# A change to a kernel

A Trainium2 kernel in raw Bass. Each change is traced through the code before it is run; then its result is given, and at the end why.

## The inputs

From the reference program:

~~~python
kernel_name = 'mk_xattn_ffn_d1_seqx_r8_4ef74f'
~~~

The reference program's inputs, by name, type and shape:

~~~text
x: float32 [32, 128, 128]
ctx_1024: float32 [32, 128, 128]
mask_BxS2_bf1: bool [32, 128]
L0_xattn_Wq: float32 [128, 128]
L0_xattn_Wkv: float32 [256, 128]
L0_xattn_Wc: float32 [128, 128]
L0_ffn_router_w: float32 [8, 128]
L0_ffn_w1: float32 [8, 512, 128]
L0_ffn_b1: float32 [8, 512]
L0_ffn_w2: float32 [8, 128, 512]
L0_ffn_b2: float32 [8, 128]
~~~

## The kernel

This version passes the check below. Parts that the changes do not touch are left out, as marked.

~~~python
import math
from contextlib import ExitStack
import concourse.bass as bass
from concourse import mybir
F32 = mybir.dt.float32
BF16 = mybir.dt.bfloat16
U8 = mybir.dt.uint8
I32 = mybir.dt.int32
U32 = mybir.dt.uint32
ALU = mybir.AluOpType
ACT = mybir.ActivationFunctionType
AX = mybir.AxisListType
P = 128
BATCH, SEQ, D = 32, 128, 128
HEADS = 16
HD = D // HEADS
PAIRS = HEADS // 2
GB = 4
GROUPS = BATCH // GB
GT = GB * SEQ
EPS = 1e-5
EXPERTS, FF = 8, 512
# ... lines 23 to 33 left out
UNITS = HEADS // 4
LAG = 3
LAST_SLOT = BATCH + LAG + 1
ROUND = BATCH // GB
# ... lines 38 to 63 stand in the diff
XT_AT = GB + 1
PROJ = P
GAP_STEP = 13
PICKED_STEP = 12
RANKS_STEP = 14
ROUTE_STEPS = 20
# ... lines 70 to 76 stand in the diff
    for _ in range(3):
        bits = np.array(rest, np.float32).view(np.uint32)
        top = np.array((int(bits) & 0xFFFF0000), np.uint32).view(np.float32)
        parts.append(float(top))
        rest = np.float32(rest - top)
    return parts
def xattn_ffn(nc, x, ctx_t, mask, mask_t, wq_t, wkv_t, wc_t, router_t, w1_t, b1, w2_t, b2, out):
    stack = ExitStack()
    with stack:
        def sb(name, shape, dt=F32):
            return stack.enter_context(nc.sbuf_tensor(name, shape, dt))
# ... lines 88 to 94 left out
        x_t = sb("x_t", [P, GT])
        mask_rows8 = sb("mask_rows8", [GROUPS, GT], U8)
        mask_rows = sb("mask_rows", [GROUPS, GT], BF16)
# ... lines 98 to 135 left out
        shift_t = [sb(f"shift_t{i}", [2 * 4 * PAIRS, SEQ], BF16) for i in range(2)]
        probs = [sb(f"probs{i}", [P, HEADS * SEQ]) for i in range(2)]
        key_terms, query_terms = (t[0:GROUPS, :].bitcast(BF16)[:, 0:SLOTS * GT].rearrange("g (s t) -> g s t", s=SLOTS)
# ... lines 139 to 143 left out
        attn_t = sb("attn_t", [P, 2, SEQ])
        y = sb("y", [P, HEADS, HD])
        y_t = sb("y_t", [P, SEQ])
# ... lines 147 to 150 left out
        b2_sb = sb("b2_sb", [P, EXPERTS * D])
        wait_taker = sb("wait_taker", [P, 1])
        iota_i = sb("iota_i", [P, EXPERTS], I32)
# ... lines 154 to 160 stand in the diff
        masked, tmp8 = ([sb(f"{name}{i}", [P, GB, EXPERTS]) for i in range(RR)] for name in ("masked", "tmp8"))
        chosen = [sb(f"chosen{i}", [P, TOPK, GB, EXPERTS]) for i in range(RR)]
        top = [[sb(f"top{k}_{i}", [P, GB]) for i in range(RR)] for k in range(TOPK)]
        index, gap, scaled_gap, ratio = ([sb(f"{name}{i}", [P, GB]) for i in range(RR)] for name in ("index", "gap", "scaled_gap", "ratio"))
        row_f = [sb(f"row_f{i}", [P, TOPK, GB]) for i in range(RR)]
        row_i = [sb(f"row_i{i}", [P, TOPK, GB], U32) for i in range(RR)]
        picked = sb("picked", [P, BATCH, EXPERTS], BF16)
        round_sum = sb("round_sum", [P, EXPERTS])
        carry = sb("carry", [P, ROUND + 1, EXPERTS], BF16)
        iota8, first_row, last_row = (sb(name, [P, EXPERTS]) for name in ("iota8", "first_row", "last_row"))
        last_row_i = sb("last_row_i", [1, EXPERTS], I32)
        pad_row = sb("pad_row", [P, ROW])
        y_out = [sb(f"y_out{i}", [P, D]) for i in range(TRING)]
        def carve(region):
            at = [0]
            def take(words):
                at[0] += words
                assert at[0] <= region.shape[1], (at[0], region.shape)
                return region[:, at[0] - words:at[0]]
            return take
        take = carve(stacks[:])
# ... lines 182 to 191 stand in the diff
        steps_at = lone(2 * EXPERTS)
        tiles_of = lone(2 * EXPERTS)
# ... lines 194 to 200 stand in the diff
        hidden = [flat[i][:, P + FF:P + 2 * FF] for i in range(2)]
        y_sum = [flat[i][:, P + 2 * FF:2 * P + 2 * FF] for i in range(2)]
        smax = [ps(f"smax{i}", [P, 4, SEQ]) for i in range(2)]
        sexp = [ps(f"sexp{i}", [P, 4, SEQ]) for i in range(2)]
        prep = ps("prep", [P, GT])
        tail = ps("tail", [P, GT])
        heads = ps("heads", [P, GT])
        feed = ps("feed", [P, GT])
# ... lines 209 to 214 stand in the diff
        down_ps = [sexp[i][:].rearrange("p i q -> p (i q)")[:, 0:D] for i in range(2)]
        xg_ps = [prep[:, 0:P], heads[:, 0:P]]
        key_terms_d = nc.dram_tensor("key_terms_d", [GROUPS, 2, SLOTS, GT], BF16, kind="Internal").ap()
        query_terms_d = nc.dram_tensor("query_terms_d", [GROUPS, 2, SLOTS, GT], BF16, kind="Internal").ap()
        mask_d = nc.dram_tensor("mask_d", [GROUPS, GT], BF16, kind="Internal").ap()
        dispatch_d = nc.dram_tensor("dispatch_d", [EXPERTS * REGION + P, ROW], F32, kind="Internal").ap()
        result_d = nc.dram_tensor("result_d", [TOPK * TOKENS, D], F32, kind="Internal").ap()
# ... lines 222 to 247 left out
        iotas_made = sem("iotas_made")
# ... lines 249 to 271 left out
        v_copied = sem("v_copied")
# ... lines 273 to 277 left out
        sexp_done = sem("sexp_done")
# ... lines 279 to 323 left out
        found_loaded = [sem(f"found_loaded{i}") for i in range(GROUPS)]
# ... lines 325 to 328 left out
        LN_PARTS = ((0, GB), (GB, 2 * GB), (2 * GB, 3 * GB), (3 * GB, 4 * GB), (4 * GB, BATCH))
# ... lines 330 to 338 left out
        def routed(eng, r, n):
            eng.wait_ge(route_steps[r % RR], ROUTE_STEPS * (r // RR) + n)
        def batches(r):
            return slice(GB * r, GB * (r + 1))
        def rows_gone(eng, r):
            eng.wait_ge(rows_sent[r % RR], 16 * TOPK * GB * (r // RR + 1))
        def feeding(s, lag):
            g, off = divmod(s + lag, GB)
            return g if off == 0 and 2 <= g < GROUPS else None
        def turning(s):
            g, off = divmod(s - XT_AT, GB)
            return g if off == 0 and 0 <= g < GROUPS else None
        def routing(s, lag):
            r, off = divmod(s - ROUTE_AT - lag, GB)
# ... lines 353 to 366 left out
        def _(sp):
# ... lines 368 to 370 left out
            def load_kmask(g):
                to, of = (kmask8[g], mask) if g < 2 else (kmask[g % RING], mask_d)
                sp.dma_start(to[:], of[g:g + 1, :].to_broadcast([P, GT])).then_inc(ctx_loaded[g % RING], 16)
            def load_ctx(g):
                sp.dma_start(ctx_sb[g % RING][:], ctx_t[:, g * GT:(g + 1) * GT]).then_inc(ctx_loaded[g % RING], 16)
                load_kmask(g)
            def load_terms(g):
                if g >= RING:
                    sp.wait_ge(sexp_done, UNITS * GB * (g - RING + 1))
                if g:
                    sp.wait_ge(terms_loaded, 32 * g)
                for tile, terms in ((kstack[g % RING], key_terms_d), (qstack[g % RING], query_terms_d)):
                    src = terms[g].rearrange("h s t -> (h s) t").rearrange("s (o t) -> s o t", o=1)
                    sp.dma_start(tile[SIDE::SLOTS], src.to_broadcast([2 * SLOTS, PAIRS, GT])).then_inc(terms_loaded, 16)
# ... lines 385 to 394 left out
            def load_shift(n):
                sp.wait_ge(shift_copied, n + 1)
                rows = qstack[n // GB % RING][SIDE::2 * SLOTS]
                sp.dma_start(rows[:, :, n % GB * SEQ:(n % GB + 1) * SEQ], shift_t[n % 2][:]).then_inc(shift_loaded[n % 2], 16)
# ... lines 399 to 421 left out
            sp.dma_start(zero_to, no_rows[:].rearrange("p (o c) -> p o c", o=1).to_broadcast([2 * SLOTS, zero_to.shape[1], GT])).then_inc(
# ... lines 423 to 468 left out
            sp.wait_ge(table_steps, FIRST_STEPS)
            experts = table_values(mybir.EngineType.SP, expert_of, 0, EXPERTS - 1)
# ... lines 471 to 477 stand in the diff
                if t == PADS_AT:
                    sp.wait_ge(table_steps, PADS_STEP)
                    pads = nc.values_load_multi_w_load_instructions(last_row_i[0:1, 0:EXPERTS], engines=(mybir.EngineType.SP,), min_val=0,
                                                                    max_val=EXPERTS * REGION - P,
                                                                    skip_runtime_bounds_check_because="counts of at most TOKENS rows bound it")[1]
                if PADS_AT <= t < PADS_AT + EXPERTS:
                    store_pad(pads[t - PADS_AT])
                if t == FIRST:
                    sp.wait_ge(table_steps, TABLE_STEPS)
                    for r in range(ROUND - RR, ROUND):
# ... lines 488 to 490 left out
                if t and bulk_at(t):
                    experts = table_values(mybir.EngineType.SP, expert_of, t, EXPERTS - 1)
# ... lines 493 to 502 left out
            for r in range(TRING):
                sp.wait_ge(y_sent[r], 16 * ((TILES - 1 - r) // TRING + 1))
# ... lines 505 to 510 left out
            sp.wait_ge(out_stored, 16 * GROUPS)
        @block.gpsimd
        def _(pool):
# ... lines 514 to 517 left out
            for m, fill in ((ident, 1.0), (centre, 1.0 - 1.0 / D), (ident_b, 1.0)):
                nc.gpsimd.affine_select(out=m[:], in_=m[:], compare_op=ALU.not_equal, fill=fill, base=0,
                                        pattern=[[-1, P]], channel_multiplier=1).then_inc(ident_made, 1)
# ... lines 521 to 530 left out
            def query_scale(part):
                first, end = LN_PARTS[part]
                pool.wait_ge(ln_var, part + 1)
                nc.gpsimd.tensor_tensor(rstd[:, first:end], var_eps[:, first:end],
                                        minus_half[:].to_broadcast([P, end - first]), ALU.pow).then_inc(ln_rstd, 1)
# ... lines 536 to 549 left out
            def split_shift(n):
# ... lines 551 to 553 left out
                pool.wait_ge(max_taken, UNITS * (n + 1))
# ... lines 555 to 571 left out
            def constants():
                nc.gpsimd.iota(iota_i[:], [[1, EXPERTS]], base=EXPERTS, channel_multiplier=0).then_inc(iotas_made, 1)
# ... lines 574 to 580 stand in the diff
                nc.gpsimd.affine_select(out=before[:], in_=before[:], compare_op=ALU.is_gt, fill=0.0, base=0,
                                        pattern=[[1, P]], channel_multiplier=-1).then_inc(ranks_set, 1)
                pool.wait_ge(iotas_made, 5)
# ... lines 584 to 591 left out
            def place_rows(r):
                if r >= RR:
                    rows_gone(pool, r - RR)
                for k in range(TOPK):
                    nc.gpsimd.tensor_copy(rows_out[r % RR][:, :, k, D + 1].bitcast(I32), place_i[:, k, batches(r)]).then_inc(rows_placed, 1)
# ... lines 597 to 600 left out
            def scale_gap(r):
                routed(pool, r, GAP_STEP)
                pool.wait_ge(ln2_rstd, r + 1)
                nc.gpsimd.tensor_tensor(scaled_gap[r % RR][:], gap[r % RR][:], rstd2[:, batches(r)], ALU.mult).then_inc(gap_scaled, 1)
            def share_ratio(r):
                pool.wait_ge(gap_scaled, r + 1)
                nc.gpsimd.tensor_tensor(ratio[r % RR][:], euler[:].to_broadcast([P, GB]), scaled_gap[r % RR][:], ALU.pow).then_inc(ratio_done, 1)
            def send_ready(r):
                routed(pool, r, ROUTE_STEPS)
                pool.wait_ge(rows_placed, TOPK * (r + 1))
# ... lines 611 to 617 left out
            def pace(s, u):
                if s < BATCH:
                    pool.wait_ge(max_taken, UNITS * s + u)
                elif s - LAG < BATCH:
                    pool.wait_ge(exp_done, UNITS * (s - LAG) + u)
            sent = [0] * ROUND
            def send_next(r):
                if sent[r] == 0:
                    send_ready(r)
                send_row(r, sent[r])
                sent[r] += 1
            for s in range(LAST_SLOT + 1):
# ... lines 630 to 653 left out
                if r is not None:
                    place_rows(r)
# ... lines 656 to 686 stand in the diff
                if not first:
                    pool.wait_ge(wait_taken, t)
                pool.wait_ge(y_gated, t + 1)
                nc.gpsimd.tensor_tensor(wait_taker[:], zero[:], zero[:], ALU.add).then_inc(wait_taken, 1)
                nc.gpsimd.indirect_dma_start(
                    out=result_d, out_offset=bass.IndirectOffsetOnAxis(ap=xg[r][:, D + 1:D + 2].bitcast(U32), axis=0),
                    in_=y_out[r][:], in_offset=None, bounds_check=TOPK * TOKENS - 1,
                    oob_is_err=False).then_inc(y_sent[r], 16)
            for t in range(TILES):
                store_tile(t, t % TRING, t == 0)
                between(t)
            assert all(sent[r] == TOPK * GB for r in range(ROUND))
        @block.scalar
        def _(act):
            act.dma_start(ctx_sb[0][:], ctx_t[:, 0:GT]).then_inc(ctx_loaded[0], 16)
# ... lines 702 to 705 left out
            zero_to = stacks[SLOTS - 1::SLOTS, 0:2 * SW].rearrange("p (o c) -> p o c", c=GT)
            act.dma_start(zero_to, no_rows[:].rearrange("p (o c) -> p o c", o=1).to_broadcast([2 * SLOTS, zero_to.shape[1], GT])).then_inc(
# ... lines 708 to 731 left out
            def copy_v(g):
# ... lines 733 to 736 left out
                nc.scalar.activation(values_at[g % 2][:, :, :, 0:HD],
                                     feed[:].rearrange("p (x h d) -> p x h d", h=2, d=HD), ACT.Copy).then_inc(v_copied, 1)
# ... lines 739 to 750 left out
            def copy_attn(n):
# ... lines 752 to 754 left out
                nc.scalar.activation(attn_t[:].rearrange("p c q -> p (c q)"), tail[:, 0:2 * SEQ], ACT.Copy).then_inc(attn_copied, 1)
            def exp(n, u):
                m, hp = u // 2, 1 - u % 2
                act.wait_ge(sexp_done, UNITS * n + u + 1)
# ... lines 759 to 762 left out
            def copy_yt(n):
# ... lines 764 to 766 left out
                nc.scalar.activation(y_t[:], prep[:, 0:SEQ], ACT.Copy).then_inc(yt_copied, 1)
# ... lines 768 to 778 left out
            def share_ratio(r):
                act.wait_ge(gap_scaled, r + 1)
                nc.scalar.activation(ratio[r % RR][:], scaled_gap[r % RR][:], ACT.Exp).then_inc(ratio_done, 1)
# ... lines 782 to 797 left out
            for s in range(LAST_SLOT + 1):
# ... lines 799 to 838 left out
                if g is not None:
                    split_q(g, feed)
# ... lines 841 to 847 stand in the diff
                if 0 <= p < BATCH:
                    residual(p)
# ... lines 850 to 865 left out
            def load_found(t):
                g, k = divmod(t - FOUND_AT, TOPK)
                if k == 0 and g == 0:
                    for r in range(TRING):
                        act.wait_ge(y_sent[r], 16 * ((OLD_TILES - 1 - r) // TRING + 1))
# ... lines 871 to 885 left out
        def _(pe):
# ... lines 887 to 915 left out
            def scores(m, e, u):
                if m is not None and UNITS * m + u >= 2:
                    pe.wait_ge(max_taken, UNITS * m + u - 1)
                if e is not None and UNITS * e + u >= 2:
                    pe.wait_ge(exp_done, UNITS * e + u - 1)
# ... lines 921 to 927 left out
                if e is not None:
                    last_exp.then_inc(sexp_done, 1)
# ... lines 930 to 936 left out
            def attend(n):
                pe.wait_ge(exp_done, UNITS * (n + 1))
                pe.wait_ge(v_copied, n // GB + 1)
# ... lines 940 to 961 left out
            def turn_y(n):
# ... lines 963 to 965 left out
                nc.tensor.transpose(prep[:, 0:SEQ], y[:].rearrange("p h d -> p (h d)"), ident[:]).then_inc(yt_done, 1)
# ... lines 967 to 1003 left out
            for s in range(LAST_SLOT + 1):
# ... lines 1005 to 1014 left out
                if g is not None:
                    pe.wait_ge(v_copied, g - 1)
# ... lines 1017 to 1023 left out
                if r is not None:
                    if r == 0:
                        pe.wait_ge(ranks_set, 2)
# ... lines 1027 to 1034 stand in the diff
                        pe.wait_ge(k_split, 6)
                    attend(a)
                if 0 < s <= BATCH:
# ... lines 1038 to 1046 left out
                if s % GB == 1 and s // GB < GROUPS:
                    g = s // GB
                    pe.wait_ge(q_split, 4 * min(g + 1, GROUPS - 1) + 2)
                    if g == 0:
                        pe.wait_ge(k_split, 2)
# ... lines 1052 to 1060 stand in the diff
                if s == 3:
                    route_outputs()
                scores(m, e, 3)
# ... lines 1064 to 1071 left out
            def turn_tile(t, i, r, first=False):
                pe.wait_ge(xg_loaded[r], ring_count(t, r))
                if not first:
# ... lines 1075 to 1085 left out
            def down(t, i, e):
# ... lines 1087 to 1089 left out
                for c in range(FC):
                    last = nc.tensor.matmul(down_ps[i], hidden[i][:, c * P:(c + 1) * P],
                                            w2_sb[:].rearrange("p e c d -> p (e c d)")[:, bass.ds(e * FF + c * D, D)],
# ... lines 1093 to 1103 stand in the diff
            pe.wait_ge(w2_loaded, 16 * EXPERTS)
            turn_tile(0, 0, 0, True)
            experts = table_values(mybir.EngineType.PE, expert_of, 0, EXPERTS - 1)
            for t in range(TILES):
                up(t, t % 2)
                if t + 1 < TILES:
# ... lines 1110 to 1112 left out
                if t == FIRST:
                    pe.wait_ge(table_steps, TABLE_STEPS)
                if t and bulk_at(t):
                    experts = table_values(mybir.EngineType.PE, expert_of, t, EXPERTS - 1)
                between(t)
            down(TILES - 1, (TILES - 1) % 2, experts[in_bulk(TILES - 1)])
        @block.vector
        def _(dve):
# ... lines 1121 to 1125 left out
            def row_stats(first, end):
                for n in range(first, end):
                    nc.vector.bn_stats(stats[:, n, :], xs[:, n, :]).then_inc(ln_stats, 1)
            def row_moments(part):
# ... lines 1130 to 1132 left out
                nc.vector.tensor_tensor(moment_sum[:, at], stats[:, at, 2], stats[:, at, 5], ALU.add).then_inc(ln_moments, 1)
# ... lines 1134 to 1136 left out
                nc.vector.tensor_scalar(moment_sum[:, at], moment_sum[:, at], 1.0 / D, EPS,
                                        ALU.mult, ALU.add).then_inc(ln_moments, 1)
                dve.wait_ge(ln_moments, 4 * part + 4)
                nc.vector.tensor_tensor(var_eps[:, at], moment_sum[:, at], diff_sq[:, at], ALU.add).then_inc(ln_var, 1)
# ... lines 1141 to 1143 left out
            def take_max(n, u):
                m, hp = u // 2, u % 2
                dve.wait_ge(smax_done, UNITS * n + u + 1)
# ... lines 1147 to 1161 left out
            def row_stats2(n):
                dve.wait_ge(resid_done, n + 1)
                nc.vector.bn_stats(stats2[:, n, :], xs[:, n, :]).then_inc(ln2_stats, 1)
            def row_moments2(n):
                dve.wait_ge(ln2_stats, n + 1)
                nc.vector.bn_aggr(moments2[:, n, :], stats2[:, n, :]).then_inc(ln2_moments, 1)
            def row_var2(r):
                at = batches(r)
                dve.wait_ge(ln2_moments, at.stop)
                nc.vector.tensor_scalar(moments2[:, at, 0], moments2[:, at, 0], -1.0, None, ALU.mult).then_inc(ln2_minus, 1)
                nc.vector.tensor_scalar(var_eps2[:, at], moments2[:, at, 1], EPS, None, ALU.add).then_inc(ln2_var, 1)
# ... lines 1173 to 1176 left out
            def top_of(r, k):
                i, src = r % RR, (logits[:, batches(r), :], masked[r % RR][:])[k]
                if k:
                    routed(dve, r, 6)
                else:
                    dve.wait_ge(resid_done, GB * (r + 1))
                nc.vector.tensor_reduce(top[k][i][:], src, AX.X, ALU.max).then_inc(route_steps[i], 1)
            def mark_equal(r, k):
                i, src = r % RR, (logits[:, batches(r), :], masked[r % RR][:])[k]
                routed(dve, r, (1, 7)[k])
                nc.vector.tensor_tensor(tmp8[i][:], src, wide(top[k], r), ALU.is_equal).then_inc(route_steps[i], 1)
            def mark_number(r, k):
                i = r % RR
                routed(dve, r, (2, 8)[k])
                nc.vector.scalar_tensor_tensor(out=tmp8[i][:], in0=tmp8[i][:], scalar=-float(EXPERTS), in1=ids(),
                                               op0=ALU.mult, op1=ALU.add).then_inc(route_steps[i], 1)
            def first_number(r, k):
                i = r % RR
                routed(dve, r, (3, 9)[k])
                nc.vector.tensor_reduce(index[i][:], tmp8[i][:], AX.X, ALU.min).then_inc(route_steps[i], 1)
            def choose(r, k):
                i = r % RR
                routed(dve, r, (4, 10)[k])
                nc.vector.scalar_tensor_tensor(out=chosen[i][:, k], in0=ids(), scalar=-float(EXPERTS), in1=wide(index, r),
                                               op0=ALU.add, op1=ALU.is_equal).then_inc(route_steps[i], 1)
            def mask_first(r):
                i = r % RR
                routed(dve, r, 5)
                nc.vector.scalar_tensor_tensor(out=masked[i][:], in0=chosen[i][:, 0], scalar=-3.0e38, in1=logits[:, batches(r), :],
                                               op0=ALU.mult, op1=ALU.add).then_inc(route_steps[i], 1)
            def pick(r):
                routed(dve, r, PICKED_STEP - 1)
                nc.vector.tensor_tensor(picked[:, batches(r), :], chosen[r % RR][:, 0], chosen[r % RR][:, 1],
                                        ALU.add).then_inc(route_steps[r % RR], 1)
            def top_gap(r):
                routed(dve, r, 7)
                nc.vector.tensor_tensor(gap[r % RR][:], top[1][r % RR][:], top[0][r % RR][:], ALU.subtract).then_inc(route_steps[r % RR], 1)
            def sum_round(r):
                routed(dve, r, PICKED_STEP)
                nc.vector.tensor_reduce(round_sum[:], picked[:, batches(r), :].rearrange("p b e -> p e b"), AX.X,
                                        ALU.add).then_inc(summed, 1)
            def carry_on(r):
                dve.wait_ge(summed, r + 1)
                if r:
                    dve.wait_ge(carried, r)
                nc.vector.tensor_tensor(carry[:, r + 1, :], carry[:, r, :], round_sum[:], ALU.add).then_inc(carried, 1)
            def row_ranks(r):
                i = r % RR
                dve.wait_ge(ranks_done, r + 1)
                nc.vector.tensor_tensor(tmp8[i][:], rank_ps[r].rearrange("p (b e) -> p b e", b=GB),
                                        first_row[:].rearrange("p (o e) -> p o e", o=1).to_broadcast([P, GB, EXPERTS]),
                                        ALU.add).then_inc(route_steps[i], 1)
# ... lines 1229 to 1234 left out
            def row_numbers(r):
                i = r % RR
                routed(dve, r, RANKS_STEP + 1)
                nc.vector.tensor_reduce(row_f[i][:].rearrange("p k b -> p (k b)"), chosen[i][:].rearrange("p k b e -> p (k b) e"), AX.X,
                                        ALU.add).then_inc(route_steps[i], 1)
# ... lines 1240 to 1243 left out
            def share_sum(r):
                i = r % RR
                dve.wait_ge(ratio_done, r + 1)
                nc.vector.tensor_scalar(index[i][:], ratio[i][:], 1.0, None, ALU.add).then_inc(route_steps[i], 1)
# ... lines 1248 to 1296 left out
            def link(ins):
                table[0] += 1
                ins.then_inc(table_steps, 1)
                dve.wait_ge(table_steps, table[0])
            def spread(t, n):
                return t.rearrange("p (e o) -> p e o", o=1).to_broadcast([1, t.shape[1], n])
            def by_tile(t, n):
                return t.rearrange("p (o e) -> p o e", o=1).to_broadcast([1, n, t.shape[1]])
            def first(t):
                return t[:, 0:FIRST * EXPERTS].rearrange("p (t e) -> p t e", e=EXPERTS)
            def rest(t):
                return t[:, 0:REST * 2 * EXPERTS].rearrange("p (t e) -> p t e", e=2 * EXPERTS)
            def hop(n, by, width):
                a, b = ends[n % 2], ends[(n + 1) % 2]
                link(nc.vector.tensor_copy(b[:, 0:by], a[:, 0:by]))
                link(nc.vector.tensor_tensor(b[:, by:width], a[:, by:width], a[:, 0:width - by], ALU.add))
            def table_first(part):
                whole = floor_ceil[:, :, 1]
                if part == 0:
                    dve.wait_ge(total_done, 1)
                    link(nc.vector.tensor_copy(count, first_total_ps[0:1, :]))
                    link(nc.vector.tensor_tensor(over.rearrange("p e k j -> p e (k j)"), spread(count, 2 * TOKENS // P),
                                                 by_tile(tile_lim, EXPERTS), ALU.is_gt))
                    link(nc.vector.tensor_reduce(floor_ceil, over, AX.X, ALU.add))
                    link(nc.vector.tensor_copy(ends[0][:, 0:EXPERTS], whole))
                    hop(0, 1, EXPERTS)
                if part == 1:
                    hop(1, 2, EXPERTS)
                    hop(2, 4, EXPERTS)
                    link(nc.vector.tensor_tensor(earlier, ends[1][:, 0:EXPERTS], whole, ALU.subtract))
                    link(nc.vector.tensor_scalar(earlier, earlier, -1.0, float(FIRST), ALU.mult, ALU.add))
# ... lines 1328 to 1339 stand in the diff
                m, a, p = s, s - LAG - 1, s - LAG - 2
                if m < BATCH:
                    take_max(m, 0)
                if s == 0:
                    split_rest(1, heads, qrest, qpart, q_split)
                if s == 7:
                    dve.wait_ge(iotas_made, 5)
                    const(nc.vector.tensor_copy(first_row[:], first_row_i[:]))
                    const(nc.vector.tensor_copy(iota8[:], iota_i[:]))
                    const(nc.vector.memset(carry[:, 0, :], 0.0))
                    const(nc.vector.memset(pad_row[:], 0.0))
# ... lines 1351 to 1357 stand in the diff
                if r is not None:
                    mark_number(r, 1)
                r = routing(s, 1)
                if r is not None:
                    choose(r, 0)
# ... lines 1363 to 1365 left out
                if 0 <= p - 1 < BATCH:
                    row_stats2(p - 1)
                r = routing(s, 0)
                if r is not None:
                    top_of(r, 0)
                r = routing(s, 2)
                if r is not None:
                    first_number(r, 1)
                if m < BATCH:
                    take_max(m, 1)
                if late:
# ... lines 1377 to 1406 left out
                if r is not None:
                    pick(r)
                    top_gap(r)
# ... lines 1410 to 1414 left out
                if late:
                    share_second(routing(s, 4))
                r = routing(s, 0)
                if r is not None:
                    first_number(r, 0)
                r = routing(s, 2)
                if r is not None:
                    sum_round(r)
# ... lines 1423 to 1428 left out
                if r is not None:
                    carry_on(r)
# ... lines 1431 to 1447 stand in the diff
                    row_moments(3)
                if s in (5, 6, 7):
                    if s == 5:
                        dve.wait_ge(x_loaded[4], 16)
# ... lines 1452 to 1492 stand in the diff
                for b in range(GB):
                    n = GB * r + b
                    nc.vector.tensor_scalar(rows_out[r % RR][:, b, 0, 0:D], xs[:, n, :], rstd2[:, n:n + 1], offset[:, n:n + 1],
                                            ALU.mult, ALU.add).then_inc(rows_normed, 1)
            def table_second(part):
                if part == 0:
                    dve.wait_ge(total_done, 2)
                    link(nc.vector.tensor_tensor(last_row[:], total_ps, first_row[:], ALU.add))
# ... lines 1501 to 1543 stand in the diff
            def add_found(g):
                part = slice(GB * g, GB * (g + 1))
                dve.wait_ge(found_loaded[g], 32)
                for k in range(TOPK):
                    nc.vector.tensor_tensor(xs[:, part, :], xs[:, part, :], found[k][:, part, :], ALU.add).then_inc(found_added, 1)
                    if not k:
                        dve.wait_ge(found_added, 2 * g + 1)
            def add_bias(t, i, e):
# ... lines 1552 to 1555 left out
                nc.vector.tensor_tensor(biased[i].rearrange("p (c t) -> p c t", c=FC),
                                        up_ps[i].rearrange("p (c t) -> p c t", c=FC), bias, ALU.add).then_inc(bias_added, 1)
            def sum_y(t, i, e):
                dve.wait_ge(down_done, t + 1)
# ... lines 1560 to 1566 stand in the diff
                before_e = experts[in_bulk(t - 1)] if t else None
                if t and bulk_at(t):
                    experts = table_values(mybir.EngineType.DVE, expert_of, t, EXPERTS - 1)
# ... lines 1570 to 1573 left out
                g, off = divmod(t - FOUND_AT - 2 * TOPK, TOPK)
                if off == 0 and 0 <= g < FIRST_GROUPS - 1:
                    add_found(g)
            sum_y(TILES - 1, (TILES - 1) % 2, experts[in_bulk(TILES - 1)])
            for g in range(FIRST_GROUPS - 1, GROUPS):
# ... lines 1579 to 1613 left out
~~~

## The check

Each version is built for the chip and then run in the instruction-level simulator with its race detector on. The run must end, and the outputs must be finite and agree with the reference within bounds. A version can fail by a data race, a semaphore race, a deadlock, NaN or inf, wrong values, a read of memory that it has not written, or a refusal by the build. The simulator fills memory that was never written with NaN and refuses most reads of bytes that still belong to an earlier tile. The race detector takes semaphore waits and drains, with what follows from them, as order. Queue order serves between TensorE's matmuls and transposes, except in the row-tile case below; on another engine it does not order a compute instruction's write after an earlier compute instruction's read, whatever the distance. It also counts as data races, when nothing orders them, two engines on one PSUM bank and 32-partition quadrant, reads included; two matmuls from different row tiles of one tiling mode into one bank and quadrant; and two Pool instructions in which different Q7 cores both read or both write the same 16 partitions, the cores being counted from each operand's start partition. A wait on an engine's compute instruction covers its earlier compute instructions. Most reads of SBUF or PSUM bytes last written under another tensor's name are refused, padding included.

## Change 1, to the kernel above

~~~diff
--- before.py
+++ after.py
@@ -38,26 +38,30 @@
 RR = 3
 ROUTE_AT = 2 * GB + 1
 SENDS = {1: 1, 2: 2, 3: 3, 4: 2}
-SENDS_LAST = {0: 3, 1: 3, 2: 2}
 RING = 3
 TOKENS = BATCH * SEQ
 TOPK = 2
 REGION = TOKENS + P
 ROW = D + 2
 TILES = TOKENS * TOPK // P + EXPERTS - 1
-FIRST_ROUNDS = 6
-FIRST_BATCHES = FIRST_ROUNDS * GB
-FIRST = FIRST_BATCHES * SEQ * TOPK // P - EXPERTS
+FIRST_ROUNDS = 5
+OLD_ROUNDS = 6
+OLD_BATCHES = OLD_ROUNDS * GB
+FIRST = FIRST_ROUNDS * GB * SEQ * TOPK // P - EXPERTS
 REST = TILES - FIRST
-OLD_TILES = FIRST + EXPERTS + 7
-FIRST_GROUPS = FIRST_BATCHES // GB
+MOST = -(-max(FIRST, REST) // 8) * 8
+TABLE = -(-TILES // 8) * 8
+OLD_TILES = OLD_BATCHES * SEQ * TOPK // P + EXPERTS - 1
+FIRST_GROUPS = OLD_BATCHES // GB
 FOUND_AT = OLD_TILES + 3
 TRING = 12
 WRING = 6
 AHEAD = 2
 BULK = 8
-PADS_AT = 24
-LAST_SENDS_AT = 8
+PADS_AT = 16
+SENDS_BEFORE = 2
+LAST_SENDS_AT = 9
+TABLE_AT = 8
 DROPPED = 2 * TOKENS + 1
 VW = 16
 WIDE = D + EXPERTS
@@ -70,7 +74,7 @@
 PAD_CONSTS = 5
 FIRST_STEPS = 20
 PADS_STEP = FIRST_STEPS + 2
-TABLE_STEPS = FIRST_STEPS + 30
+TABLE_STEPS = FIRST_STEPS + 33
 def bf16_parts(value):
     import numpy as np
     rest, parts = np.float32(value), []
@@ -154,7 +158,7 @@
         place_i = sb("place_i", [P, TOPK, BATCH], I32)
         first_row_i = sb("first_row_i", [P, EXPERTS], I32)
         tile_lim_i = sb("tile_lim_i", [1, 2 * TOKENS // P], I32)
-        tile_no_i = sb("tile_no_i", [1, FIRST], I32)
+        tile_no_i = sb("tile_no_i", [1, MOST], I32)
         before = sb("before", [P, P], BF16)
         ones_b = sb("ones_b", [P, P], BF16)
         rows_out = [sb(f"rows_out{i}", [P, GB, TOPK, ROW]) for i in range(RR)]
@@ -182,10 +186,10 @@
         found = [take(BATCH * D).rearrange("p (b d) -> p b d", b=BATCH) for _ in range(TOPK)]
         assert 2 * BATCH * D == 4 * SW
         xg = [take(ROW) for _ in range(TRING)]
-        lone = carve(take(2 * TOKENS // P + FIRST + 2 * TILES + 8 * EXPERTS + 2 * EXPERTS * (TOKENS // P) + 12 * EXPERTS + 1
-                          + 2 * max(FIRST * EXPERTS, REST * 2 * EXPERTS) + 2 * FIRST)[0:1])
-        tile_lim, tile_no = lone(2 * TOKENS // P), lone(FIRST)
-        expert_of, start_of = (lone(TILES).bitcast(I32) for _ in range(2))
+        lone = carve(take(2 * TOKENS // P + MOST + 2 * TABLE + 8 * EXPERTS + 2 * EXPERTS * (TOKENS // P) + 12 * EXPERTS + 1
+                          + 2 * max(FIRST * EXPERTS, REST * 2 * EXPERTS) + 2 * MOST)[0:1])
+        tile_lim, tile_no = lone(2 * TOKENS // P), lone(MOST)
+        expert_of, start_of = (lone(TABLE)[:, 0:TILES].bitcast(I32) for _ in range(2))
         count, done, earlier, ceil_new = (lone(EXPERTS) for _ in range(4))
         floor_ceil = lone(2 * EXPERTS).rearrange("p (e k) -> p e k", k=2)
         ends = [lone(2 * EXPERTS) for _ in range(2)]
@@ -194,7 +198,7 @@
         first_at = lone(2 * EXPERTS + 1)
         over = lone(2 * EXPERTS * (TOKENS // P)).rearrange("p (e k j) -> p e k j", e=EXPERTS, k=2)
         passed, passed2 = (lone(max(FIRST * EXPERTS, REST * 2 * EXPERTS)) for _ in range(2))
-        expert_f, start_f = lone(FIRST), lone(FIRST)
+        expert_f, start_f = lone(MOST), lone(MOST)
         flat = [probs[i][:] for i in range(2)]
         xg_t = [flat[i][:, 0:P] for i in range(2)]
         biased = [flat[i][:, P:P + FF] for i in range(2)]
@@ -209,6 +213,7 @@
         shift_ps = prep[:].bitcast(BF16)[0:2 * 4 * PAIRS, 6 * SEQ:7 * SEQ]
         heads_ps = heads[:, 0:2 * SEQ].rearrange("p (h c) -> p h c", c=VW)
         first_total_ps, total_ps = feed[:, GT - EXPERTS:GT], tail[:, GT - EXPERTS:GT]
+        old_total_ps = tail[:, GT - 2 * EXPERTS:GT - EXPERTS]
         rank_ps = [(tail if r == ROUND - 1 else feed)[:, 0:GB * EXPERTS] for r in range(ROUND)]
         proj_ps = prep[:, PROJ:PROJ + WIDE]
         up_ps = [smax[i][:].rearrange("p i q -> p (i q)") for i in range(2)]
@@ -471,7 +476,7 @@
             starts = table_values(mybir.EngineType.SP, start_of, 0, EXPERTS * REGION)
             for t in range(AHEAD):
                 load_w1(t, t, experts[t])
-            sp.wait_ge(sexp_done, UNITS * FIRST_BATCHES)
+            sp.wait_ge(sexp_done, UNITS * OLD_BATCHES)
             for r in range(FIRST_ROUNDS - RR, FIRST_ROUNDS):
                 rows_gone(sp, r)
             for t in range(TILES):
@@ -574,7 +579,7 @@
                 nc.gpsimd.iota(place_i[:], [[TOKENS, TOPK], [1, BATCH]], base=0, channel_multiplier=BATCH).then_inc(iotas_made, 1)
                 nc.gpsimd.iota(first_row_i[:], [[REGION, EXPERTS]], base=0, channel_multiplier=0).then_inc(iotas_made, 1)
                 nc.gpsimd.iota(tile_lim_i[:], [[P - 1, 2], [P, TOKENS // P]], base=0, channel_multiplier=0).then_inc(iotas_made, 1)
-                nc.gpsimd.iota(tile_no_i[:], [[1, FIRST]], base=0, channel_multiplier=0).then_inc(iotas_made, 1)
+                nc.gpsimd.iota(tile_no_i[:], [[1, MOST]], base=0, channel_multiplier=0).then_inc(iotas_made, 1)
                 nc.gpsimd.memset(ones_b[:], 1.0).then_inc(ranks_set, 1)
                 nc.gpsimd.memset(before[:], 1.0).then_inc(before_set, 1)
                 pool.wait_ge(before_set, 1)
@@ -656,31 +661,31 @@
                 r = routing(s, 3)
                 if r is not None:
                     scale_gap(r)
-                    if r >= FIRST_ROUNDS:
+                    if r >= OLD_ROUNDS:
                         share_ratio(r)
                 n = 0
                 for lag, count in SENDS.items():
                     r = routing(s, 3 + lag)
-                    if r is not None and r < FIRST_ROUNDS - 1:
+                    if r is not None and r < OLD_ROUNDS:
                         for _ in range(count):
                             n += 1
                             if n > 1:
                                 pace(s, n)
                             send_next(r)
-                if s - LAST_SLOT + len(SENDS_LAST) > 0:
-                    for _ in range(SENDS_LAST[s - LAST_SLOT + len(SENDS_LAST) - 1]):
-                        send_next(FIRST_ROUNDS - 1)
                 r = routing(s, 3)
                 if r is not None:
                     copy_rows(r)
-            for _ in range(TOPK * GB):
-                send_next(FIRST_ROUNDS)
+            for _ in range(SENDS_BEFORE):
+                send_next(ROUND - 2)
             row_scale(ROUND - 1)
             place_rows(ROUND - 1)
-            scale_gap(ROUND - 1)
-            share_ratio(ROUND - 1)
             def between(t):
-                n, off = divmod(t - LAST_SENDS_AT, 3)
+                if t < TOPK * GB - SENDS_BEFORE:
+                    send_next(ROUND - 2)
+                if t == 3:
+                    scale_gap(ROUND - 1)
+                    share_ratio(ROUND - 1)
+                n, off = divmod(t - LAST_SENDS_AT, 2)
                 if off == 0 and 0 <= n < TOPK * GB:
                     send_next(ROUND - 1)
             def store_tile(t, r, first=False):
@@ -841,7 +846,7 @@
                 if s % GB == 1 and s // GB < GROUPS:
                     copy_v(s // GB)
                 r = routing(s, 3)
-                if r is not None and r < FIRST_ROUNDS:
+                if r is not None and r < OLD_ROUNDS:
                     share_ratio(r)
                 if 0 <= e < BATCH:
                     exp(e, 3)
@@ -1027,8 +1032,8 @@
                     pe.wait_ge(q_split, 4 * min(r + 4, GROUPS - 1) + 2)
                     if r == FIRST_ROUNDS:
                         pe.wait_ge(table_steps, 1)
-                    elif r == FIRST_ROUNDS - 1:
-                        pe.wait_ge(v_copied, GROUPS)
+                    elif r > FIRST_ROUNDS:
+                        routed(pe, r - 1, RANKS_STEP)
                     rank(r)
                 if 0 <= a < BATCH:
                     if a == 0:
@@ -1052,9 +1057,9 @@
                     if g >= 3:
                         routed(pe, g - 3, RANKS_STEP)
                     project_v(g)
-                if s == ROUTE_AT + GB * FIRST_ROUNDS:
+                if s == ROUTE_AT + GB * FIRST_ROUNDS + 1:
                     pe.wait_ge(carried, FIRST_ROUNDS)
-                    routed(pe, FIRST_ROUNDS - 1, RANKS_STEP)
+                    pe.wait_ge(v_copied, GROUPS)
                     nc.tensor.matmul(first_total_ps, ones_b[:], carry[:, FIRST_ROUNDS, :], start=True, stop=True).then_inc(total_done, 1)
                 if s == 2:
                     centre_router()
@@ -1093,11 +1098,12 @@
                                             start=(c == 0), stop=(c == FC - 1))
                 last.then_inc(down_done, 1)
             def between(t):
-                if t == 1:
+                if t == 4:
                     rank(ROUND - 1)
-                if t == 4:
+                if t == TABLE_AT - 1:
                     pe.wait_ge(carried, ROUND)
                     routed(pe, ROUND - 1, RANKS_STEP)
+                    nc.tensor.matmul(old_total_ps, ones_b[:], carry[:, OLD_ROUNDS, :], start=True, stop=True)
                     nc.tensor.matmul(total_ps, ones_b[:], carry[:, ROUND, :], start=True, stop=True).then_inc(total_done, 1)
             pe.wait_ge(resid_done, BATCH)
             pe.wait_ge(table_steps, FIRST_STEPS)
@@ -1328,12 +1334,12 @@
                     link(nc.vector.scalar_tensor_tensor(out=done, in0=earlier, scalar=0.0, in1=whole, op0=ALU.max, op1=ALU.min))
                 if part == 2:
                     link(nc.vector.tensor_scalar(steps_at[:, 0:EXPERTS], whole, -float(P), float(REGION), ALU.mult, ALU.add))
-                    link(nc.vector.tensor_tensor(first(passed), spread(tile_no, EXPERTS), by_tile(ends[1][:, 0:EXPERTS], FIRST), ALU.is_ge))
-                    link(nc.vector.tensor_reduce(expert_f, first(passed), AX.X, ALU.add))
-                    link(nc.vector.tensor_copy(expert_of[:, 0:FIRST], expert_f))
+                    link(nc.vector.tensor_tensor(first(passed), spread(tile_no[:, 0:FIRST], EXPERTS), by_tile(ends[1][:, 0:EXPERTS], FIRST), ALU.is_ge))
+                    link(nc.vector.tensor_reduce(expert_f[:, 0:FIRST], first(passed), AX.X, ALU.add))
+                    link(nc.vector.tensor_copy(expert_of[:, 0:FIRST], expert_f[:, 0:FIRST]))
                     link(nc.vector.tensor_tensor(first(passed2), first(passed), by_tile(steps_at[:, 0:EXPERTS], FIRST), ALU.mult))
-                    link(nc.vector.tensor_reduce(start_f, first(passed2), AX.X, ALU.add))
-                    link(nc.vector.scalar_tensor_tensor(out=start_of[:, 0:FIRST], in0=tile_no, scalar=float(P), in1=start_f,
+                    link(nc.vector.tensor_reduce(start_f[:, 0:FIRST], first(passed2), AX.X, ALU.add))
+                    link(nc.vector.scalar_tensor_tensor(out=start_of[:, 0:FIRST], in0=tile_no[:, 0:FIRST], scalar=float(P), in1=start_f[:, 0:FIRST],
                                                         op0=ALU.mult, op1=ALU.add))
                     assert table[0] == FIRST_STEPS, table[0]
             for s in range(LAST_SLOT + 1):
@@ -1351,7 +1357,7 @@
                     const(nc.vector.memset(pad_row[:, D + 1:D + 2].bitcast(I32), DROPPED))
                     assert consts[0] == PAD_CONSTS
                 r = routing(s, 4)
-                late = r is not None and r < FIRST_ROUNDS - 1
+                late = r is not None and r < OLD_ROUNDS
                 if late:
                     row_indices(r)
                 r = routing(s, 2)
@@ -1431,17 +1437,17 @@
                 r = routing(s, 3)
                 if r is not None:
                     row_numbers(r)
-                if r is not None and r >= FIRST_ROUNDS - 1:
+                if r is not None and r >= OLD_ROUNDS:
                     row_indices(r)
                     share_sum(r)
                     share_first(r)
                     share_second(r)
-                if s == LAST_SLOT - 4:
-                    dve.wait_ge(sexp_done, UNITS * FIRST_BATCHES)
+                if s == BATCH - 2:
+                    dve.wait_ge(sexp_done, UNITS * OLD_BATCHES)
                     const(nc.vector.tensor_copy(tile_lim, tile_lim_i[:]))
                     const(nc.vector.tensor_copy(tile_no, tile_no_i[:]))
-                if LAST_SLOT - 3 <= s < LAST_SLOT:
-                    table_first(s - LAST_SLOT + 3)
+                if BATCH - 1 <= s < BATCH + 2:
+                    table_first(s - BATCH + 1)
                 if s == 4:
                     dve.wait_ge(x_loaded[3], 16)
                     row_stats(3 * GB, 4 * GB)
@@ -1452,41 +1458,46 @@
                     row_stats((16, 22, 27)[s - 5], (22, 27, 32)[s - 5])
                     if s == 7:
                         row_moments(4)
-            def route_last(r):
-                row_stats2(BATCH - 1)
-                top_of(r, 0)
-                row_moments2(BATCH - 1)
-                mark_equal(r, 0)
-                row_var2(r)
-                mark_number(r, 0)
-                first_number(r, 0)
-                choose(r, 0)
-                mask_first(r)
-                top_of(r, 1)
-                mark_equal(r, 1)
-                mark_number(r, 1)
-                first_number(r, 1)
-                choose(r, 1)
-                pick(r)
-                top_gap(r)
-                sum_round(r)
-                carry_on(r)
+            def route_last(r, part):
+                if part == 0:
+                    row_stats2(BATCH - 1)
+                    top_of(r, 0)
+                    row_moments2(BATCH - 1)
+                    mark_equal(r, 0)
+                    row_var2(r)
+                    mark_number(r, 0)
+                if part == 1:
+                    first_number(r, 0)
+                    choose(r, 0)
+                    mask_first(r)
+                    top_of(r, 1)
+                    mark_equal(r, 1)
+                    mark_number(r, 1)
+                if part == 2:
+                    first_number(r, 1)
+                    choose(r, 1)
+                    pick(r)
+                    top_gap(r)
+                    sum_round(r)
+                    carry_on(r)
             def between(t):
                 r = ROUND - 1
-                if t == 1:
+                if t < 3:
+                    route_last(r, t)
+                if t == 3:
                     norm_rows(r)
-                if t == 2:
+                if t == 5:
                     row_ranks(r)
                     row_terms(r)
-                if t == 3:
+                if t == 6:
                     row_numbers(r)
                     row_indices(r)
-                if t == 4:
+                if t == 7:
                     share_sum(r)
                     share_first(r)
                     share_second(r)
-                if 6 <= t < 16:
-                    table_second(t - 6)
+                if 0 <= t - TABLE_AT < 18:
+                    table_second(t - TABLE_AT)
             def norm_rows(r):
                 dve.wait_ge(offset_made, r + 1)
                 rows_gone(dve, r - RR)
@@ -1501,43 +1512,47 @@
                     link(nc.vector.tensor_copy(last_row_i[:], last_row[0:1, :]))
                     assert table[0] == PADS_STEP
                     link(nc.vector.tensor_tensor(count, last_row[0:1, :], first_row[0:1, :], ALU.subtract))
-                if part == 1:
+                if part in (1, 3):
+                    if part == 3:
+                        link(nc.vector.tensor_copy(count, old_total_ps[0:1, :]))
                     link(nc.vector.tensor_tensor(over[:, :, 0, :], spread(count, TOKENS // P),
                                                  tile_lim[:, 0:TOKENS // P].rearrange("p (o j) -> p o j", o=1).to_broadcast([1, EXPERTS, TOKENS // P]),
                                                  ALU.is_gt))
+                if part == 2:
                     link(nc.vector.tensor_reduce(ceil_new, over[:, :, 0, :], AX.X, ALU.add))
+                if part == 4:
+                    link(nc.vector.tensor_reduce(floor_ceil[:, :, 0], over[:, :, 0, :], AX.X, ALU.add))
                     link(nc.vector.tensor_tensor(tiles_of[:, 0:EXPERTS], floor_ceil[:, :, 0], done, ALU.subtract))
-                if part == 2:
+                if part == 5:
                     link(nc.vector.tensor_tensor(tiles_of[:, EXPERTS:], ceil_new, floor_ceil[:, :, 0], ALU.subtract))
                     link(nc.vector.scalar_tensor_tensor(out=first_at[:, 0:EXPERTS], in0=done, scalar=float(P), in1=first_row[0:1, :],
                                                         op0=ALU.mult, op1=ALU.add))
                     link(nc.vector.scalar_tensor_tensor(out=first_at[:, EXPERTS:2 * EXPERTS], in0=floor_ceil[:, :, 0], scalar=float(P),
                                                         in1=first_row[0:1, :], op0=ALU.mult, op1=ALU.add))
-                if part == 3:
+                if part == 6:
                     link(nc.vector.memset(first_at[:, 2 * EXPERTS:], float(EXPERTS * REGION)))
                     link(nc.vector.tensor_copy(ends[0], tiles_of))
-                    hop(0, 1, 2 * EXPERTS)
-                if part == 4:
-                    hop(1, 2, 2 * EXPERTS)
-                    hop(2, 4, 2 * EXPERTS)
-                if part == 5:
-                    hop(3, 8, 2 * EXPERTS)
+                if 7 <= part < 11:
+                    hop(part - 7, 1 << (part - 7), 2 * EXPERTS)
+                if part == 11:
                     link(nc.vector.tensor_tensor(steps_at, first_at[:, 1:], first_at[:, 0:2 * EXPERTS], ALU.subtract))
-                if part == 6:
                     link(nc.vector.scalar_tensor_tensor(out=steps_at, in0=tiles_of, scalar=-float(P), in1=steps_at,
                                                         op0=ALU.mult, op1=ALU.add))
+                if part == 12:
                     link(nc.vector.tensor_tensor(rest(passed), spread(tile_no[:, 0:REST], 2 * EXPERTS), by_tile(ends[0], REST), ALU.is_ge))
-                if part == 7:
+                if part == 13:
                     link(nc.vector.tensor_reduce(expert_f[:, 0:REST], rest(passed), AX.X, ALU.add))
+                if part == 14:
                     link(nc.vector.tensor_tensor(rest(passed2), rest(passed), by_tile(steps_at, REST), ALU.mult))
+                if part == 15:
                     link(nc.vector.tensor_reduce(start_f[:, 0:REST], rest(passed2), AX.X, ALU.add))
-                if part == 8:
+                if part == 16:
                     link(nc.vector.scalar_tensor_tensor(out=start_f[:, 0:REST], in0=tile_no[:, 0:REST], scalar=float(P), in1=start_f[:, 0:REST],
                                                         op0=ALU.mult, op1=ALU.add))
                     link(nc.vector.tensor_scalar(start_of[:, FIRST:], start_f[:, 0:REST], first_at[:, 0:1], float(EXPERTS * REGION),
                                                  ALU.add, ALU.min))
+                if part == 17:
                     link(nc.vector.tensor_scalar(start_f[:, 0:REST], expert_f[:, 0:REST], float(EXPERTS), float(EXPERTS), ALU.is_ge, ALU.mult))
-                if part == 9:
                     link(nc.vector.tensor_tensor(expert_f[:, 0:REST], expert_f[:, 0:REST], start_f[:, 0:REST], ALU.subtract))
                     link(nc.vector.tensor_scalar(expert_of[:, FIRST:], expert_f[:, 0:REST], float(EXPERTS - 1), None, ALU.min))
                     assert table[0] == TABLE_STEPS, table[0]
@@ -1560,7 +1575,6 @@
                 if t >= 2:
                     dve.wait_ge(y_gated, t - 1)
                 nc.vector.tensor_tensor(y_sum[i], down_ps[i], b2_sb[:, bass.ds(e * D, D)], ALU.add).then_inc(y_summed, 1)
-            route_last(ROUND - 1)
             dve.wait_ge(bias_loaded, 32)
             experts = table_values(mybir.EngineType.DVE, expert_of, 0, EXPERTS - 1)
             for t in range(TILES):
~~~

### Trace

1. Diff, in order.
- Constants: FIRST_ROUNDS 6→5, so FIRST = 40-8 = 32, REST = 71-32 = 39, MOST = 40, TABLE = 72. OLD_ROUNDS = 6 and OLD_TILES = 48+7 = 55, as before. PADS_AT 16, LAST_SENDS_AT 9, TABLE_AT 8, TABLE_STEPS FIRST_STEPS+33.
- `tile_no_i`, `tile_no`, `expert_of`, `start_of`, `expert_f`, `start_f`: widths or reserved words now written with MOST and TABLE. `old_total_ps`: tail columns 496..503.
- SP: `sexp_done` wait at 96 as before; `rows_gone` for rounds 2..4.
- Pool: round 5 uses SENDS; round 6 sends 2 rows before tiles and 6 within; round 7's gap and ratio at t=3, sends from t=9 by twos.
- ACT: `share_ratio` for r<6, as before.
- PE: waits at `rank`, first total at slot 30, rank(7) at t=4, two totals at t=7.
- DVE: late path for r<6, constants at s=30, `table_first` at s=31..33, `route_last` in three parts at t=0..2, later steps shifted, `table_second` in 18 parts from t=8, old total copied in part 3.

2. Does the carved space suffice? `lone` reserves 64+40+144+64+512+96+1+1248+80 = 2249 words. The takes are 64+40+144+32+16+32+16+16+17+512+1248+80 = 2217. The outer carve uses 8192+1560+2249 = 12001 words. SW = 2048 from `2 * BATCH * D == 4 * SW`; six k/q ring tiles suggest 12288 words, though the declaration is left out. The old end was 11743, in the same 2048-word block as 12001. `rest(passed)` needs 39*16 = 624, exactly `max(256, 624)`.

3. May DVE write that block at s=30? Slot 2 is last used by group 5, batches 20..23. `dve.wait_ge(sexp_done, UNITS * OLD_BATCHES)` waits for 96, batch 23's last score. PE reaches it at s=26.

4. Are 32 full tiles certain after five rounds? Rows total 5120, or 40 tiles; eight floors sum to at least 33. `done` is clipped to `whole`, summing to 32. SP waits for rounds 2, 3 and 4; the `rows_sent` targets 128, 256 and 256 also cover rounds 0 and 1. Could round 5 fill `rows_sent[2]` to 128 early? `place_rows(5)` first runs `rows_gone(pool, 2)`, so it cannot.

5. First total on PE at s = 9+20+1 = 30. It writes feed 504..511. Was the removed `routed(pe, FIRST_ROUNDS - 1, RANKS_STEP)` necessary? At s=29, `g=7` runs `routed(pe, g - 3, RANKS_STEP)`, which is round 4, so DVE's feed read is finished. `pe.wait_ge(v_copied, GROUPS)` closes ACT's read of feed. `carried` 5 comes from DVE at s=27.

6. rank(5) waits `table_steps` 1. Its PE slot's lag line is left out; `row_numbers` at lag 3 and project_v(3)'s wait on round 0 at s=13 point to lag 3, thus s=32. DVE issues step 1 at the end of s=31. Its needs there include PE's scores of s=31 and `total_done` from s=30, both before PE's s=32. No cycle appears. Step 1 is the copy out of feed, so rank(5) cannot collide with it, and v_copied 8 follows from the total. rank(6) at s=36 takes `routed(pe, 5, RANKS_STEP)`, from DVE's s=32.

7. Late path for round 5: DVE `row_indices` and shares run at s=33, and Pool sends at s=33..36 with 1+2+3+2 = 8 rows. Pool's `send_ready(5)` needs step 20 of DVE's s=33, the pattern rounds 0..4 use. Round 6: `share_ratio` on Pool at s=36, shares on DVE at s=36; sends 2+6 = 8 (t=0..5). Round 7 sends at t=9,11,...,23, 8 rows. The final assert holds.

8. Does Pool's `row_scale(ROUND - 1)` before tile 0 now hang? Its body is left out, but its input `row_var2(7)` is in DVE `between(0)`. That point needs tile 0's up product and bias addition, hence SP's load and PE. SP needs only rounds up to 4, all sent. No printed line there needs Pool's tile loop, so DVE arrives. DVE `norm_rows` at t=3 needs `offset_made` 8 and `rows_gone(4)`, both earlier.

9. Round 7 chain: pick and gap on DVE t=2; Pool t=3 scales the gap after step 13. PE rank(7) at t=4; DVE `row_ranks` t=5; Pool's ratio precedes DVE's t=7 `share_sum`. Pool t=3 needs y_gated 4, hence DVE's sum_y(3), at iteration 4, before t=7. The lines producing round 7's second row copy are left out; whether ACT waits there for the moved `norm_rows` cannot be seen.

10. PSUM tail. PE t=7 waits `carried` 8 and `routed(pe, ROUND - 1, RANKS_STEP)`, so DVE's rank read at t=5 is over. Does the second `start=True` spoil the first total? The Trainium skill's PSUM page says first_mm clears bits, not data; the columns differ and neither accumulates further. `total_done` is on the second matmul and, matmuls completing in program order, covers the first. DVE reads tail at t=8 and t=11, after PE's last write. ACT's attention copies precede `resid_done` BATCH. The fp32 operands are legal for VectorE, with one PSUM input.

11. `table_second` steps: part 0 gives 3; parts 1..6 give 1,1,2,2,3,2; hops give 8; part 11 gives 2; parts 12..15 give 4; part 16 gives 2; part 17 gives 3. Sum 33, equal to TABLE_STEPS less FIRST_STEPS. Hops 0..3 use distances 1,2,4,8 and end in `ends[0]`, which part 12 reads.
`count` is overwritten in part 3 after part 1 used it, and `over` after part 2 reduced it; `link` waits between. `done` was saved before `floor_ceil[:, :, 0]` is replaced.

12. Values. done ≤ floor5 ≤ ceil6 ≤ ceil8, so no count is negative. ceil6 sums to at most 55 = OLD_TILES, so the first six groups are finished before `load_found`. The full total is at most 71. `carry[:, 6, :]` keeps its six-round value, at most 24 per partition, exact in bf16.

13. Tile-phase waits. SP t=16 needs step 22, set at DVE t=8, with tiles 0..15 loaded. Pads are stored t=16..23, before 32, beyond every real row. SP t=32 needs the table from DVE t=25 and round 7 from Pool t=23; tiles up to 31 are already loaded. PE's turn of tile 32 waits for SP. The bulk lines are left out; 32 is a multiple of 8, as 40 was.

14. Weighing: no printed line gives a fault. The riskiest new access is rank(5) against the first total in feed, closed by `pe.wait_ge(table_steps, 1)`; next is the old total in tail, closed by `total_done`. Residual risk lies in the unseen ACT tile lines and PE's rank lag. The forecast is a pass.

Verdict before the run: it passes the check (chance of passing: 80 in 100).

### Result

The version passed the check. It also gave the right result on a Trainium2 chip.

## Why change 1 passed

A near version failed with a data race:

~~~text
RaceCondition: Single-core race (core 0)
READ(row_i1) without proper synchronization with prior op WRITE(row_i1) which is DVE instruction #427, but this READ is only synchronized with DVE instructions through #425.
Prior Instruction I-10675 : DVE TensorCopy wait:S[route_steps1]>=36 out=[dt.uint32@row_i1_set:[[8, 128], [1, 8]]] in=[dt.float32@row_f1_set:[[8, 128], [1, 8]]]  update:S[route_steps1]++1
[cut]
~~~

From that version to this one:

~~~diff
--- before.py
+++ after.py
@@ -1438,5 +1438,5 @@
                 if r is not None:
                     row_numbers(r)
-                if r is not None and r >= FIRST_ROUNDS - 1:
+                if r is not None and r >= OLD_ROUNDS:
                     row_indices(r)
                     share_sum(r)
~~~

The easiest place to break was the split of the DVE route tail. FIRST_ROUNDS fell to 5 while OLD_ROUNDS stayed 6. One path is guarded by `late = r is not None and r < OLD_ROUNDS` at `routing(s, 4)`, the other by `r >= OLD_ROUNDS` at `routing(s, 3)`. Rounds 0 to 5 take the first and round 6 the second. Round 7 would reach lag 3 only at s=40, after LAST_SLOT, so it runs its tail in `between` at t=6 and t=7. Thus `row_indices` and the shares run once per round.

In the near version the second guard was `r >= FIRST_ROUNDS - 1`, that is r >= 4, so rounds 4 and 5 ran the tail twice. The message fits round 4: `row_i1` is 4 % 3, and the wait of 36 is ROUTE_STEPS * 1 + 16, the step after `row_numbers`. The first run brings `route_steps1` to 40, which lets `send_ready(4)` pass. The second run rewrites `row_i1` with nothing ordering it against a reader that waited only for 40. The cut message names no reader. Likely it is Pool's use for round 4's sends, and #427 the second copy.

The rule is from the message and `routed`: a wait on step 20 covers the indices only if each step is issued once. The simulator passed this version, and the chip run was correct.

The trace in hindsight. The forecast was right. Step 7 came closest to the deciding place: it put round 5's `row_indices` at s=33 and round 6's shares at s=36, but did not test whether the two guards overlap for rounds 4 and 5. The recounts hold: 2249 and 2217 words, 12001 and 11743, and 33 table steps. Step 2 inferred the size of `stacks`, step 6 inferred the rank lag from other lines, and step 9 left the ACT row copy open; these rested on left-out lines. The pass settles that the build found space and that no race or deadlock arose there in the run.

To carry over. When one round constant is split into two, list for every round which guarded copy of a counted step sequence runs, and check that the guards neither overlap nor leave a gap, since a doubled sequence makes the semaphore target arrive before the last write.
